# A change to a kernel

A Trainium2 kernel in raw Bass. Each change is traced through the code before it is run; then its result is given, and at the end why.

## The inputs

From the reference program:

~~~python
kernel_name = 'mk_recurrent_d2_jaxref_r4_2cc86b'
~~~

The reference program's inputs, by name, type and shape:

~~~text
L0_attn_hidden: float32 [8, 512, 256]
L0_attn_W_in: float32 [1024, 256]
L0_attn_conv_w: float32 [512, 1, 4]
L0_attn_conv_b: float32 [512]
L0_attn_Wx: float32 [96, 512]
L0_attn_Wdt: float32 [512, 64]
L0_attn_bdt: float32 [512]
L0_attn_A_log: float32 [512, 16]
L0_attn_D: float32 [512]
L0_attn_conv_w_b: float32 [512, 1, 4]
L0_attn_conv_b_b: float32 [512]
L0_attn_Wx_b: float32 [96, 512]
L0_attn_Wdt_b: float32 [512, 64]
L0_attn_bdt_b: float32 [512]
L0_attn_A_b_log: float32 [512, 16]
L0_attn_D_b: float32 [512]
L0_attn_W_out: float32 [256, 512]
L0_ffn_Wr: float32 [8, 256]
L0_ffn_br: float32 [8]
L0_ffn_Wl1: float32 [8, 256, 1024]
L0_ffn_bl1: float32 [8, 1024]
L0_ffn_Wl2: float32 [8, 512, 256]
L0_ffn_bl2: float32 [8, 256]
L0_ffn_biases_N: float32 [8]
L1_attn_ln1_g: float32 [256]
L1_attn_ln1_b: float32 [256]
L1_attn_wq: float32 [256, 256]
L1_attn_wk: float32 [256, 256]
L1_attn_wv: float32 [256, 256]
L1_attn_wo: float32 [256, 256]
L1_attn_ln2_g: float32 [256]
L1_attn_ln2_b: float32 [256]
L1_attn_cms_w1: float32 [3, 256, 1024]
L1_attn_cms_b1: float32 [3, 1024]
L1_attn_cms_w2: float32 [3, 1024, 256]
L1_attn_cms_b2: float32 [3, 256]
L1_ffn_W: float32 [256, 256]
L1_ffn_b: float32 [256]
L1_ffn_V_r: float32 [256, 32]
L1_ffn_C: float32 [256, 32]
~~~

## The kernel

This version passes the check below. Parts that the changes do not touch are left out, as marked.

~~~python
import concourse.bass as bass
from concourse import mybir
from contextlib import ExitStack
P = 128
NB, L, DM = 8, 512, 256
DI, NS, R, KC = 512, 16, 64, 4
NE, HE = 8, 512
NH, HD = 16, 16
LV, HID = 3, 1024
RX = R + 2 * NS
RC = 32
NC = L // P
TC = NB * NC
KD = DM // P
DB = DI // P
HB = HE // P
HF = DB // 2
EPS = 1e-5
RING = 2
HS = 4
TPB = -(-(2 * TC + NE - 1) // (NB * RING)) * RING
T0 = (TPB + 1) // 2
NT = TPB * NB - T0
assert NT >= 2 * TC + NE - 1
CW = 0
CB = CW + 2 * DB * KC
# ... lines 27 to 29 left out
NCOL0 = AL + 2 * DB * NS
# ... lines 31 to 35 left out
class Chain:
    def __init__(self, eng, sem, base=0):
        self.eng, self.sem, self.base, self.n = eng, sem, base, 0
    def mark(self, ins):
        self.n += 1
        ins.then_inc(self.sem, 1)
    def link(self, ins):
        self.mark(ins)
        self.eng.wait_ge(self.sem, self.base + self.n)
def apart(eng, sem):
    eng.sem_inc(sem, 1)
def bass_mamba_moe_then_linear_attention_mlp(nc, x, w_inT, w_xT, w_dtT, w_outT, cols0, rows0, w_rT, wl1, bl1c, wl2, bl2,
# ... lines 48 to 56 left out
    xnT_dram = scratch("xnT_scratch", (NB, P, KD, L))
    xg_dram = scratch("xg_scratch", (NT * P, DM))
    yg_dram = scratch("yg_scratch", (NT * P, DM))
    b_dram = scratch("b_scratch", (2, NS, L))
    s_dram = scratch("s_scratch", (NB, P, NC, DM))
# ... lines 62 to 64 left out
    with ctx:
        def sb(name, shape, dt=f32, where=ctx):
            return where.enter_context(nc.sbuf_tensor(name, shape, dt))
        def sem(name):
            return ctx.enter_context(nc.semaphore(name))
# ... lines 70 to 72 left out
        idle = sem("idle")
# ... lines 74 to 77 left out
        def s0(name, shape, dt=f32):
            return sb(name, shape, dt, lay0)
        w_in = s0("w_in", [P, KD, 2 * DI])
        w_x = s0("w_x", [P, 2, DB, P])
        w_dt = s0("w_dt", [P, 2, DI])
        w_out = s0("w_out", [P, DB, DM])
        cols = s0("cols", [P, NCOL0])
        held = s0("held", [P, TC * DM])
# ... lines 86 to 88 left out
        N_W1, N_W2, N_YA = KD * 2 * HE, HB * DM, NC * DI
        assert RING * (N_W1 + N_W2) + N_YA <= TC * DM
        w_sem = sem("weights_in")
        N_W = 6
        placed, zeroed, grouped = sem("placed"), sem("zeroed"), [sem("grouped_early"), sem("grouped_late")]
        EARLY = 22
        layR = ExitStack()
        with layR:
            def sr(name, shape, dt=f32):
                return sb(name, shape, dt, layR)
            xaT = [sr(f"xaT{i}", [P, KD, L]) for i in range(2)]
# ... lines 100 to 119 left out
            wr_in = sem("routing_in")
            xa_in = [sem(f"xa_in{b}") for b in range(NB)]
            g0, gz, v0 = sem("routing_consts"), sem("zero_tile"), sem("routing_chain")
            var0, std0, xa_ready, aT_ps, aT_ready, aT_out = (sem(n) for n in ("var0", "std0", "xa_ready", "aT_ps", "aT_ready", "aT_out"))
            sc_ps, shift, exped, chosen, cnt_ps = (sem(n) for n in ("sc_ps", "shift", "exped", "chosen", "cnt_ps"))
            aT_outs = [sem("aT_out0"), sem("aT_out1")]
# ... lines 126 to 128 left out
            def _(sp):
                for b in range(NB):
# ... lines 131 to 137 left out
                for i in range(TPB):
                    if i < NB:
# ... lines 140 to 148 left out
                for q in aT_outs:
                    sp.wait_ge(q, 16 * NB // 2)
                sp.wait_ge(zeroed, 16 * TPB)
            @blockR.gpsimd
            def _(pool):
                def step(ins):
                    count[0] += 1
                    ins.then_inc(g0, 1)
# ... lines 157 to 159 left out
                step(nc.gpsimd.memset(w_x[:, :, :, RX:], 0.0))
                step(nc.gpsimd.memset(w_dt[R:, :, :], 0.0))
                step(nc.gpsimd.memset(ident[:, :], 0.0))
                step(nc.gpsimd.affine_select(out=ident[:, :], in_=ident[:, :], compare_op=ALU.not_equal, fill=1.0, base=0,
                                             pattern=[[-1, P]], channel_multiplier=1))
                step(nc.gpsimd.memset(ones[:, :], 1.0))
                step(nc.gpsimd.affine_select(out=before[:, :], in_=ones[:, :], compare_op=ALU.is_gt, fill=0.0, base=0,
                                             pattern=[[1, P]], channel_multiplier=-1))
                for t, by, n in ((iota_e, 1, NE), (iota_c, P, TC), (iota_t, 1, NT)):
                    step(nc.gpsimd.iota(t[:, :], pattern=[[by, n]], base=0, channel_multiplier=0,
                                        allow_small_or_imprecise_dtypes=True))
            @blockR.scalar
            def _(act):
                for b in range(NB):
                    act.wait_ge(var0, b + 1)
                    nc.scalar.activation(sd[:, NC * b:NC * (b + 1)], rs[:, NC * b:NC * (b + 1)], ACT.Sqrt).then_inc(std0, 1)
                    for k in range(KD):
# ... lines 177 to 179 left out
                        nc.scalar.activation(xaT[b % 2][:, k, :], bankR[2 * (b % 2) + k][:, :], ACT.Copy).then_inc(aT_ready, 1)
# ... lines 181 to 183 left out
            def _(dve):
# ... lines 185 to 187 left out
                for b in range(NB):
# ... lines 189 to 196 left out
                    nc.vector.tensor_scalar(rs[:, cs[0]:cs[-1] + 1], mv[:, cs[0]:cs[-1] + 1, 1], EPS, None, ALU.add).then_inc(var0, 1)
# ... lines 198 to 209 left out
                tt(sc[:, :, :], bankR[7][:, 0:TC * NE].rearrange("p (c e) -> p c e", e=NE), over_chunks(rows[:, 0, :]), ALU.add)
                tt(sb_[:, :, :], sc[:, :, :], over_chunks(rows[:, 1, :]), ALU.add)
# ... lines 212 to 222 left out
                nc.vector.tensor_tensor(ms[:, :, :], m0[:, :, :], m1[:, :, :], ALU.add).then_inc(chosen, 1)
# ... lines 224 to 226 left out
                for e in range(NE):
                    last = nc.vector.tensor_tensor_scan(cum[:, :, e], ones[:, 0:TC], tmp[:, :, e], 0.0, ALU.mult, ALU.add)
# ... lines 229 to 233 left out
                ch.link(nc.vector.tensor_tensor_scan(ends[:, :, 0], ones[:, 0:NE], ntl[:, :, 0], 0.0, ALU.mult, ALU.add))
# ... lines 235 to 237 left out
                tt(cum[:, :, :], cum[:, :, :], bankR[5][:, 0:TC * NE].rearrange("p (c e) -> p c e", e=NE), ALU.add)
                tt(cum[:, :, :], cum[:, :, :], base[:, :, 0].rearrange("p (c e) -> p c e", c=1).broadcast_to(whole), ALU.add)
# ... lines 240 to 262 left out
            def _(pe):
# ... lines 264 to 272 left out
                for b in range(NB):
# ... lines 274 to 286 left out
        with lay0:
            one_row = s0("one_row", [1, P])
            xnT = s0("xnT", [P, KD, L])
            xpad = s0("xpad", [P, DB, L + 2 * (KC - 1)])
            zs = s0("zs", [P, DB, L])
            xc = [s0(f"xc{i}", [P, DB, L]) for i in range(2)]
            dt = [s0(f"dt{i}", [P, DB, L]) for i in range(2)]
            u = [s0(f"u{i}", [P, DB, L]) for i in range(2)]
            xdT = s0("xdT", [P, L])
            ct = [s0(f"ct{i}", [P, NC, NS]) for i in range(2)]
            bb = [s0(f"bb{i}", [P, 2, L]) for i in range(2)]
# ... lines 298 to 303 stand in the diff
            w2 = [part(RING * N_W1 + i * N_W2, N_W2, DM) for i in range(RING)]
            b1 = [s0(f"b1_{i}", [P, 2 * HB]) for i in range(RING)]
            b2 = [s0(f"b2_{i}", [1, DM]) for i in range(RING)]
            xg = [s0(f"xg{i}", [P, DM]) for i in range(RING)]
# ... lines 308 to 314 stand in the diff
            prep = ps("prep", [P, 512], lay0)
            setup_v, setup_g, setup_a, taps_ready = sem("setup_v"), sem("setup_g"), sem("setup_a"), sem("taps_ready")
            xnT_in, p_ps, p_used = sem("xnT_in"), sem("prep_ps"), sem("prep_used")
            xc_ready = sem("xc_ready")
# ... lines 319 to 325 stand in the diff
            xgT_ps, xgT_ready, a_ps, b_ps, sa_ready, hE_ready, l2_ps, yg_ready = (
                sem(n) for n in ("xgT_ps", "xgT_ready", "a_ps", "b_ps", "sa_ready", "hE_ready", "l2_ps", "yg_ready"))
            PREP = {s: [] for s in range(2 * NS)}
            for k, s in enumerate((0, 1, 6, 7)):
                PREP[s].append(("proj", k))
            for k, s in enumerate((2, 4, 8, 10)):
                PREP[s].append(("conv", k))
            PREP[10].append(("silu", 0))
            PREP[12].append(("xd", 0))
# ... lines 335 to 339 left out
            USES = [(what, k) for s in range(2 * NS) for what, k in PREP[s] if what not in ("silu", "soft")]
            N_USE = len(USES)
            def use_of(what, k, unit):
                return N_USE * unit + USES.index((what, k))
            def soft(eng, d, unit, quarter):
# ... lines 345 to 347 left out
                if quarter < 2:
                    eng.tensor_tensor(dt[d][:, h, :], dt[d][:, h, :], u[d][:, h, :], ALU.add).then_inc(dt_sum, 1)
# ... lines 350 to 352 left out
            def tile_pieces(d):
                out = {s: [] for s in range(2 * NS)}
# ... lines 355 to 358 left out
            NONE = {s: [] for s in range(2 * NS)}
            def units(b, last):
                for d in range(2):
                    yield d, 2 * b + d, tile_pieces(d) if d == 1 or later(b) else NONE, not (last and d == 1)
            def batches(eng, body):
                body(0, False)
                with eng.Fori(0, NB - 2) as b:
                    body(b + 1, False)
                body(NB - 1, True)
            def unit_is_first(unit):
                return not later(unit)
            def later(number):
                return not (isinstance(number, int) and number == 0)
            block = lay0.enter_context(nc.Block())
            @block.sync
            def _(sp):
                def load_tile(t, i):
# ... lines 376 to 379 left out
                    sp.dma_start(w2[r][:, :, :], wl2[e].rearrange("(k p) d -> p k d", p=P)).then_inc(e_in[r], 16)
# ... lines 381 to 384 left out
                def store_b(d, unit):
                    sp.wait_ge(p_used, use_of("xd", 0, unit) + 1)
                    sp.dma_start(b_dram[d], xdT[R:R + NS, :]).then_inc(b_stored, 16)
# ... lines 388 to 398 left out
                def body(b, last):
                    for d, unit, tiles, more in units(b, last):
                        for n in range(NS):
                            if n == 4 and d == 0 and not last:
                                sp.wait_ge(p_used, use_of("proj", DB - 1, unit + 1) + 1)
                                sp.dma_start(xnT[:, :, :], xnT_dram[b + 1]).then_inc(xnT_in, 16)
                            if n == NS - 2 and unit_is_first(unit):
# ... lines 406 to 411 left out
                            if n == NS - 2 and d == 0 and later(b):
# ... lines 413 to 421 left out
                            if n % 2 == 0:
                                p = n // 2 + 3
                                if p < NS // 2 or more:
                                    sp.wait_ge(dBu_ready, NS * unit + n + 4)
                                    load_pair(d if p < NS // 2 else 1 - d, p % (NS // 2))
                batches(sp, body)
                sp.wait_ge(so_ready, 2 * NB)
                sp.dma_start(s_dram[NB - 1], so[:, :, :]).then_inc(so_stored, 16)
                sp.wait_ge(so_stored, 16 * (NB + 1))
# ... lines 431 to 433 left out
            def _(pool):
# ... lines 435 to 442 left out
                for c in range(TC - EARLY, TC):
                    group(c, grouped[0])
                def state(d, unit, n):
                    step = NS * unit + n
                    if n == 0:
                        pool.wait_ge(u_ready, 2 * unit + 2)
                    if n % 2 == 0:
                        pool.wait_ge(bb_in[n // 2 % 2], 16 * (4 * unit + n // 4 + 1))
                    if later(unit) or n >= HS:
# ... lines 452 to 460 stand in the diff
                            if n >= NS - 3 and more:
# ... lines 462 to 474 stand in the diff
                      .then_inc(so_ready, 1)
                def prepare(what, k, d, unit, b=0, first=False):
                    if what not in ("silu", "soft"):
                        use = use_of(what, k, unit)
                        act.wait_ge(p_ps, use + 1)
                    if what == "proj":
                        if d == 1 and k == 0 and later(b):
                            act.wait_ge(y_ready, b)
                        if d == 0:
                            nc.scalar.activation(xpad[:, k, KC - 1:KC - 1 + L], prep[:, :], ACT.Copy).then_inc(p_used, 1)
                        else:
                            nc.scalar.activation(zs[:, k, :], prep[:, :], ACT.Copy).then_inc(p_used, 1)
                    elif what == "conv":
                        if k == 0 and d == 0 and not (isinstance(unit, int) and unit < 2):
                            act.wait_ge(y_read, DB * (unit - 1))
                        nc.scalar.activation(xc[d][:, k, :], prep[:, :], ACT.Identity,
                                             bias=cols[:, CB + DB * d + k:CB + DB * d + k + 1]).then_inc(p_used, 1)
                    elif what == "silu":
                        act.wait_ge(p_used, use_of("conv", DB - 1, unit) + 1)
# ... lines 494 to 496 left out
                    elif what == "xd":
                        if not first:
                            act.wait_ge(b_stored, 16 * unit)
                        nc.scalar.activation(xdT[:, :], prep[:, :], ACT.Copy).then_inc(p_used, 1)
                    elif what == "c":
                        turned_c = prep[:, :].rearrange("p (c n) -> p c n", n=P)[:, :, R + NS:RX]
                        nc.scalar.activation(ct[d][:, :, :], turned_c, ACT.Copy)\
                          .then_inc(p_used, 1)
                    elif what == "dt":
                        if k == 0 and not (isinstance(unit, int) and unit < 2):
                            act.wait_ge(dBu_ready, NS * (unit - 1))
                        bias = cols[:, BD + DB * d + k:BD + DB * d + k + 1]
                        nc.scalar.activation(dt[d][:, k, :], prep[:, :], ACT.Relu, bias=bias)
                        nc.scalar.activation(u[d][:, k, :], prep[:, :], ACT.Abs, bias=bias).then_inc(p_used, 1)
                        act.wait_ge(p_used, use + 1)
                        nc.scalar.activation(u[d][:, k, :], u[d][:, k, :], ACT.Exp, scale=-1.0).then_inc(a_chain, 1)
# ... lines 513 to 515 left out
                def decay(d, unit, n, j):
                    step = NS * unit + n
                    if n == 0 and j == 0:
                        act.wait_ge(dt_sum, 2 * unit + 2)
                    act.wait_ge(scan_done, 2 * step + j + 1)
                    for k in range(HF * j, HF * j + HF):
                        at = AL + (d * DB + k) * NS + n
                        if d == 0:
                            dst, src = dA[j][:, k % HF, 1:], dt[d][:, k, 1:]
                        else:
# ... lines 526 to 531 stand in the diff
                        act.wait_ge(xgT_ps, t + 1)
                        nc.scalar.activation(xgT[:, :, :], moe[:, 0:DM].rearrange("p (k t) -> p k t", t=P), ACT.Copy)\
                          .then_inc(xgT_ready, 1)
                    elif piece == "a":
                        act.wait_ge(a_ps, t + 1)
                        for m in range(HB):
                            last = nc.scalar.activation(sa[:, m, :], moe[:, m * P:(m + 1) * P], ACT.Silu, bias=b1[r][:, m:m + 1])
                        last.then_inc(sa_ready, 1)
                    elif piece == "down":
                        act.wait_ge(l2_ps, t + 1)
                        act.wait_ge(y_st[r], 16 * (TPB // RING * b + i // RING + 1))
                        nc.scalar.activation(yg[r][:, :], moe[:, 0:DM], ACT.Copy).then_inc(yg_ready, 1)
                def body(b, last):
                    for d, unit, tiles, more in units(b, last):
# ... lines 546 to 551 stand in the diff
                                    decay(1 - d, unit + 1, n + 3 - NS, j)
                                for piece, i in tiles[s]:
                                    tile(piece, b, i)
                                if more:
                                    for what, k in PREP[s]:
                                        prepare(what, k, 1 - d, unit + 1, b)
                                if d == 0 and s in OUT and later(b):
                                    if OUT[s] == 0:
                                        act.wait_ge(so_stored, 16 * b)
                                    output(b - 1, OUT[s], prep)
                for s in range(2 * NS):
                    for what, k in PREP[s]:
                        prepare(what, k, 0, 0, 0, True)
                act.wait_ge(setup_v, 1)
                for n in range(3):
                    for j in range(2):
                        decay(0, 0, n, j)
                batches(act, body)
                act.wait_ge(so_stored, 16 * NB)
                for h, src in enumerate((prep, moe)):
                    output(NB - 1, h, src)
            @block.vector
# ... lines 574 to 581 stand in the diff
                dve.wait_ge(setup_a, 1)
                a_cols = cols[:, AL:AL + 2 * DB * NS]
                nc.vector.tensor_scalar(a_cols, a_cols, -1.0, None, ALU.mult).then_inc(setup_v, 1)
                def scan(d, unit, n, j):
                    step = NS * unit + n
                    dve.wait_ge(dA_ready, 2 * step + j + 1)
                    if j == 0:
                        dve.wait_ge(dBu_ready, step + 1)
                    h = hs[n % HS][:, HF * j:HF * j + HF, :].rearrange("p k l -> p (k l)")
                    decay = dA[j][:, :, :].rearrange("p k l -> p (k l)")
                    if d == 1:
                        h = h[:, ::-1]
                    nc.vector.tensor_tensor_scan(h, decay, h, 0.0, ALU.mult, ALU.add).then_inc(scan_done, 1)
                def weigh(d, unit, n, c):
                    step = NS * unit + n
                    if n == 0 and c == 0:
                        dve.wait_ge(p_used, use_of("c", 0, unit) + 1)
                    dve.wait_ge(hT_ready, 4 * step + c + 1)
                    if n == 0:
                        ins = nc.vector.tensor_scalar(yacc[:, c, :], hT[c % 2][:, :], ct[d][:, c, n:n + 1], None, ALU.mult)
# ... lines 602 to 614 stand in the diff
                def finish(d, unit, b):
                    dst = ysum if d == 0 else xc[1]
                    if d == 0 and later(b):
                        dve.wait_ge(o_ps, 2 * b)
                    for k in range(DB):
                        dve.wait_ge(yb_ps, DB * unit + k + 1)
                        nc.vector.scalar_tensor_tensor(
                            out=dst[:, k, :], in0=xc[d][:, k, :], scalar=cols[:, SD + DB * d + k:SD + DB * d + k + 1],
                            in1=hT[k % 2][:, :], op0=ALU.mult, op1=ALU.add).then_inc(y_read, 1)
# ... lines 624 to 626 left out
                    Chain(dve, y_chain, b).link(nc.vector.tensor_tensor(ysum[:, :, :], ysum[:, :, :], xc[1][:, :, :], ALU.add))
                    nc.vector.scalar_tensor_tensor(out=ysum[:, :, :], in0=ysum[:, :, :], scalar=0.5, in1=zs[:, :, :],
                                                   op0=ALU.mult, op1=ALU.mult).then_inc(y_ready, 1)
                def body(b, last):
                    for d, unit, tiles, more in units(b, last):
                        for n in range(NS):
                            for j in range(2):
                                if n + 2 < NS:
                                    scan(d, unit, n + 2, j)
                                elif more:
                                    scan(1 - d, unit + 1, n + 2 - NS, j)
# ... lines 638 to 644 stand in the diff
                    soft(dve, 0, 0, quarter)
                for n in range(2):
                    for j in range(2):
                        scan(0, 0, n, j)
                dve.wait_ge(grouped[0], 16 * 2 * EARLY)
                batches(dve, body)
            @block.tensor
            def _(pe):
                mm = nc.tensor.matmul
                pe.wait_ge(w_sem, 16 * N_W)
                pe.wait_ge(setup_g, 1)
                def prepare(what, k, d, unit, b, first=False):
                    if what in ("silu", "soft"):
                        return
                    use = use_of(what, k, unit)
                    if what == "proj" and k == 0 and d == 0:
                        pe.wait_ge(xnT_in, 16 * (b + 1))
                    if not (first and use == 0):
                        pe.wait_ge(p_used, use)
                    if what == "proj":
# ... lines 665 to 667 left out
                        for j in range(KD):
                            last = mm(prep[:, :], w_in[:, j, at:at + P], xnT[:, j, :], start=(j == 0), stop=(j == KD - 1))
                    elif what == "conv":
                        if first and k == 0:
                            pe.wait_ge(taps_ready, 2 * DB * KC)
                        for t in range(KC):
                            at = t if d == 0 else 2 * (KC - 1) - t
                            last = mm(prep[:, :], taps[:, (d * DB + k) * KC + t, :], xpad[:, k, at:at + L], start=(t == 0), stop=(t == KC - 1))
                    elif what == "xd":
                        pe.wait_ge(xc_ready, unit + 1)
                        for j in range(DB):
                            last = mm(prep[:, :], w_x[:, d, j, :], xc[d][:, j, :], start=(j == 0), stop=(j == DB - 1))
# ... lines 680 to 682 left out
                    elif what == "dt":
                        last = mm(prep[:, :], w_dt[:, d, k * P:(k + 1) * P], xdT[:, :], start=True, stop=True)
                    last.then_inc(p_ps, 1)
                def output(h, dst):
                    for c in range(2 * h, 2 * h + 2):
                        for k in range(DB):
                            last = mm(dst[:, DM * (c % 2):DM * (c % 2 + 1)], ysum[:, k, c * P:(c + 1) * P],
                                      w_out[:, k, :], start=(k == 0), stop=(k == DB - 1))
                    last.then_inc(o_ps, 1)
                def turn(unit, n, c):
# ... lines 693 to 699 stand in the diff
                def tile(piece, b, i):
                    t, r = TPB * b + i, i % RING
                    if piece == "x":
                        pe.wait_ge(e_in[r], 80 * (TPB // RING * b + i // RING + 1))
                        pe.wait_ge(yg_ready, t + 1)
                        for k in range(KD):
                            last = nc.tensor.transpose(moe[:, k * P:(k + 1) * P], xg[r][:, k * P:(k + 1) * P], ident[:, :])
                        last.then_inc(xgT_ps, 1)
                    elif piece in ("a", "b"):
                        if piece == "a":
                            pe.wait_ge(xgT_ready, t + 1)
                        else:
                            pe.wait_ge(sa_ready, t + 1)
                        at = 0 if piece == "a" else HB
                        for m in range(HB):
                            for k in range(KD):
                                last = mm(moe[:, m * P:(m + 1) * P], w1[r][:, k, (at + m) * P:(at + m + 1) * P], xgT[:, k, :],
                                          start=(k == 0), stop=(k == KD - 1))
                        last.then_inc(a_ps if piece == "a" else b_ps, 1)
# ... lines 719 to 725 stand in the diff
                        for n in range(NS):
                            for j in range(2):
                                s = 2 * n + j
                                for c in (2 * j, 2 * j + 1):
                                    if n == 0 and j == 0 and later(unit):
                                        pe.wait_ge(y_read, DB * (unit - 1) + c + 3)
                                    turn(unit, n, c)
                                for piece, i in tiles[s]:
                                    tile(piece, b, i)
                                if more:
                                    for what, k in PREP[s]:
                                        prepare(what, k, 1 - d, unit + 1, b + d)
                                if d == 0 and s in OUT and later(b):
                                    if OUT[s] == 0:
                                        pe.wait_ge(y_ready, b)
                                        pe.wait_ge(p_used, N_USE * (unit + 2))
                                    else:
                                        pe.wait_ge(so_ready, 2 * b - 1)
# ... lines 744 to 750 stand in the diff
                                last = nc.tensor.transpose(hT[k % 2][:, c * P:(c + 1) * P], yacc[:, c, k * P:(k + 1) * P], ident[:, :])
                            last.then_inc(yb_ps, 1)
                for s in range(2 * NS):
                    for what, k in PREP[s]:
                        prepare(what, k, 0, 0, 0, True)
                batches(pe, body)
                pe.wait_ge(y_ready, NB)
                pe.wait_ge(p_used, 2 * NB * N_USE)
                pe.wait_ge(yg_ready, NT + 1)
                for h, dst in enumerate((prep, moe)):
                    output(h, dst)
        lay1 = ExitStack()
        with lay1:
# ... lines 764 to 788 left out
            xmT = s1("xmT", [P, KD, L])
            hT = s1("hT", [P, KD, L])
            qT = s1("qT", [P, KD, L])
            kT = [s1(f"kT{i}", [P, KD, L]) for i in range(2)]
# ... lines 793 to 796 left out
            yT = s1("yT", [P, KD, L])
            fT = s1("fT", [RC, L])
            mT = [s1(f"mT{lv}", [P, KD, L]) for lv in range(LV)]
            gl = [s1(f"gl{i}", [P, L]) for i in range(2)]
# ... lines 801 to 807 left out
            wa_sem, wc_sem, set1_g = sem("attention_weights_in"), sem("cms_weights_in"), sem("set1_g")
            xs_in, head_read, o_ready, o_stored, l_used = (sem(n) for n in ("xs_in", "head_read", "o_ready", "o_stored", "l_used"))
            cur_ready, y_in, moe_sum, moe_tanh = (sem(n) for n in ("cur_ready", "y_in", "moe_sum", "moe_tanh"))
            chain1, chain2, var1, std1, n1_ready = (sem(n) for n in ("stage1_chain", "stage2_chain", "var1", "std1", "n1_ready"))
            bT_ps, bT_ready, qk_ps, q_ready, kv_ps, kv_ready = (sem(n) for n in ("bT_ps", "bT_ready", "qk_ps", "q_ready", "kv_ps", "kv_ready"))
            f_ps, f_ready, g_ps, g_sum, g_tanh = (sem(n) for n in ("f_ps", "f_ready", "g_ps", "g_sum", "g_tanh"))
            s_ps, sm_ready, m_ps, m_ready, y_ps, yt_ready = (sem(n) for n in ("s_ps", "sm_ready", "m_ps", "m_ready", "y_ps", "yt_ready"))
            yT_ps, yT_ready, wo_ps, n2_ready = (sem(n) for n in ("yT_ps", "yT_ready", "wo_ps", "n2_ready"))
            t2_ps, m_in, h_ps, gl_ready, l_ps, l_ready = (sem(n) for n in ("t2_ps", "m_in", "h_ps", "gl_ready", "l_ps", "l_ready"))
            N_WA, N_WC = 7, 2
            BESIDE = {n: [] for n in range(LV * HM)}
            BESIDE[0].append(("moe", 0))
# ... lines 820 to 836 left out
            def all_batches(eng, run):
                run(0, None)
                with eng.Fori(0, NB - 1) as i:
                    run(i + 1, i)
                run(None, NB - 1)
# ... lines 842 to 844 left out
            def _(sp):
# ... lines 846 to 853 left out
                for dst, src in ((wqkv_sb, wqkv), (wo_sb, wo), (wf_sb, w_fT), (vr_sb, v_r)):
                    sp.dma_start(dst[:, :, :], src.rearrange("(k p) m -> p k m", p=P)).then_inc(wa_sem, 16)
# ... lines 856 to 859 left out
                for dst, src in ((cms1_sb, cms1), (cms2_sb, cms2)):
                    sp.dma_start(dst[:, :, :, :], src.rearrange("l (k p) m -> p l k m", p=P)).then_inc(wc_sem, 16)
                sp.wait_ge(head_read, 1)
                load(1)
                with sp.Fori(0, NB - 2) as b:
# ... lines 865 to 867 left out
                store(NB - 2)
                store(NB - 1)
                sp.wait_ge(o_stored, 16 * (NB + 1))
            @block1.gpsimd
            def _(pool):
                def step(ins):
                    count[0] += 1
                    ins.then_inc(set1_g, 1)
                    pool.wait_ge(set1_g, count[0])
                def gather(b):
# ... lines 878 to 880 left out
                    for c in range(NC):
                        for k, dst in enumerate((ya, yb)):
                            nc.gpsimd.indirect_dma_start(
                                out=dst[:, c, :], out_offset=None, in_=yg_dram,
# ... lines 885 to 887 left out
                for t in (mask, hmask, par):
                    step(nc.gpsimd.memset(t[:], 1.0))
                step(nc.gpsimd.affine_select(out=mask[:, :, :], in_=mask[:, :, :], compare_op=ALU.is_ge, fill=0.0, base=0,
# ... lines 891 to 893 left out
                step(nc.gpsimd.affine_select(out=heads, in_=heads, compare_op=ALU.is_ge, fill=0.0, base=0, pattern=hp,
                                             channel_multiplier=1))
                step(nc.gpsimd.affine_select(out=heads, in_=heads, compare_op=ALU.is_ge, fill=0.0, base=HD - 1,
                                             pattern=[[0, KD], [HD, P // HD], [0, HD]], channel_multiplier=-1))
                odd = hmask[:, 0, :].rearrange("p (h o e) -> p o h e", o=2, e=HD)
                for o in range(2):
                    step(nc.gpsimd.tensor_tensor(par[:, o:o + 1], odd[:, o, 0, 0:1], odd[:, o, 1, 0:1], ALU.add))
                    for h in range(2, P // HD // 2):
                        step(nc.gpsimd.tensor_tensor(par[:, o:o + 1], par[:, o:o + 1], odd[:, o, h, 0:1], ALU.add))
                with pool.Fori(0, NB - 1) as b:
# ... lines 904 to 908 left out
            def _(act):
# ... lines 910 to 912 left out
                def stage1(a, piece, c):
                    if piece == "moe":
                        act.wait_ge(moe_sum, a + 1)
                        nc.scalar.activation(th[:, :, :], xh[:, :, :], ACT.Tanh, scale=0.5).then_inc(moe_tanh, 1)
# ... lines 917 to 919 left out
                    elif piece == "x":
                        for k in range(KD):
                            act.wait_ge(bT_ps, 4 * a + k + 1)
                            nc.scalar.activation(hT[:, k, :], bank[k][:, :], ACT.Identity, bias=col(O1 + k), scale=col(G1 + k))\
                              .then_inc(bT_ready, 1)
                        for k in range(KD):
                            act.wait_ge(bT_ps, 4 * a + KD + k + 1)
                            nc.scalar.activation(xmT[:, k, :], bank[2 + k][:, :], ACT.Copy).then_inc(bT_ready, 1)
                    elif piece == "q":
                        for k in range(KD):
                            act.wait_ge(qk_ps, 4 * a + k + 1)
                            nc.scalar.activation(qT[:, k, :], bank[k][:, :], ACT.Copy).then_inc(q_ready, 1)
                    elif piece == "k":
                        for k in range(KD):
# ... lines 934 to 936 left out
                            for o in range(2):
                                nc.scalar.activation(kT[o][:, k, :], bank[2 + k][:, :], ACT.Copy, scale=par[:, o:o + 1])\
                                  .then_inc(q_ready, 1)
                    elif piece == "f":
                        act.wait_ge(f_ps, a + 1)
                        nc.scalar.activation(fT[:, :], bank[0][0:RC, :], ACT.Copy).then_inc(f_ready, 1)
                    elif piece == "silu":
                        act.wait_ge(g_sum, a + 1)
                        nc.scalar.activation(th[:, :, :], gt[:, :, :], ACT.Tanh, scale=0.5).then_inc(g_tanh, 1)
                    elif piece == "state":
                        act.wait_ge(y_ps, NC * a + c + 1)
                        nc.scalar.activation(yt[:, c, :], bank[2][:, 0:DM], ACT.Copy).then_inc(yt_ready, 1)
                    elif piece == "yT":
                        for k in range(KD):
                            act.wait_ge(yT_ps, KD * a + k + 1)
                            nc.scalar.activation(yT[:, k, :], bank[k][:, :], ACT.Copy).then_inc(yT_ready, 1)
                    elif piece == "t2":
                        for k in range(KD):
                            act.wait_ge(t2_ps, KD * a + k + 1)
                            nc.scalar.activation(mT[0][:, k, :], bank[k][:, :], ACT.Identity, bias=col(O2 + k), scale=col(G2 + k))\
# ... lines 957 to 968 left out
            def _(dve):
                dve.wait_ge(wa_sem, 16 * N_WA)
                dve.sem_inc(l_used, 1)
                def norm_head(src, ch):
# ... lines 973 to 979 left out
                    nc.vector.tensor_scalar(rs1[:, :], mv1[:, :, 1], EPS, None, ALU.add).then_inc(var1, 1)
                def norm_tail(dst, src, a, nth, ch):
                    dve.wait_ge(std1, 3 * a + nth + 1)
                    ch.link(nc.vector.reciprocal(rs1[:, :], sd1[:, :]))
                    for c in range(NC):
                        last = nc.vector.tensor_scalar(dst[:, c, :], src[:, c, :], mv1[:, c, 0:1], rs1[:, c:c + 1],
# ... lines 986 to 991 left out
                def stage1(a, piece, c, ch):
                    if piece == "moe":
# ... lines 994 to 996 left out
                        for c in range(NC):
                            ch.link(nc.vector.tensor_scalar(xh[:, c, :], ya[:, c, :], share[:, 0, bass.ds(NC * a + c, 1)], None, ALU.mult))
                            last = nc.vector.scalar_tensor_tensor(out=xh[:, c, :], in0=yb[:, c, :], scalar=share[:, 1, bass.ds(NC * a + c, 1)],
                                                                  in1=xh[:, c, :], op0=ALU.mult, op1=ALU.add)
# ... lines 1001 to 1003 left out
                        ch.link(nc.vector.scalar_tensor_tensor(out=xh[:, :, :], in0=th[:, :, :], scalar=1.0, in1=xh[:, :, :],
                                                               op0=ALU.add, op1=ALU.mult))
                        ch.link(nc.vector.scalar_tensor_tensor(out=xh[:, :, :], in0=xh[:, :, :], scalar=0.5, in1=s_in[:, :, :],
                                                               op0=ALU.mult, op1=ALU.mult))
                        nc.vector.tensor_tensor(x1s[:, :, :], xin[:, :, :], xh[:, :, :], ALU.add).then_inc(head_read, 1)
# ... lines 1009 to 1020 left out
                    elif piece == "gate":
                        for h in range(2):
                            dve.wait_ge(g_ps, 2 * a + h + 1)
                            last = nc.vector.tensor_tensor(gt[:, pair(h), :], wide(1 + h), rows_sb[:, 0:1, :].broadcast_to([P, 2, DM]),
                                                           ALU.add)
# ... lines 1026 to 1042 left out
                    elif piece == "silu":
                        dve.wait_ge(g_tanh, a + 1)
                        ch.link(nc.vector.scalar_tensor_tensor(out=gt[:, :, :], in0=th[:, :, :], scalar=1.0, in1=gt[:, :, :],
                                                               op0=ALU.add, op1=ALU.mult))
                    elif piece == "wo":
                        for h in range(2):
                            dve.wait_ge(wo_ps, 2 * a + h + 1)
                            last = nc.vector.tensor_tensor(xm[:, pair(h), :], xm[:, pair(h), :], wide(2 + h), ALU.add)
                        ch.link(last)
                        norm_head(xm, ch)
                    elif piece == "norm2":
                        norm_tail(xh, xm, a, 2, ch).then_inc(n2_ready, 1)
                        dve.wait_ge(n2_ready, a + 1)
                        ch.link(nc.vector.tensor_tensor(xm[:, :, :], xm[:, :, :], rows_sb[:, 1:2, :].broadcast_to([P, NC, DM]), ALU.add))
                        ch.link(nc.vector.scalar_tensor_tensor(out=xm[:, :, :], in0=xm[:, :, :], scalar=0.5, in1=gt[:, :, :],
                                                               op0=ALU.mult, op1=ALU.mult))
                        ch.link(nc.vector.tensor_tensor(x1s[:, :, :], x1s[:, :, :], xm[:, :, :], ALU.add))
                def run(a, m):
# ... lines 1061 to 1063 left out
                    if m is not None:
# ... lines 1065 to 1072 left out
                        nc.vector.tensor_tensor(ot[:, :, :], ot[:, :, :], xo[:, :, :], ALU.add).then_inc(o_ready, 1)
# ... lines 1074 to 1082 left out
            def _(pe):
                mm = nc.tensor.matmul
# ... lines 1085 to 1090 left out
                def scores(a, c, rs):
# ... lines 1092 to 1095 left out
                    for h in range(4):
                        k, o = h // 2, h % 2
                        for r in rs:
                            last = mm(bank[r % 2][:, h * P:(h + 1) * P], kT[o][32 * r:32 * r + 32, k, cs], qT[32 * r:32 * r + 32, k, cs],
# ... lines 1100 to 1102 left out
                def values(a, c, rs):
                    for r in rs:
                        pe.wait_ge(sm_ready, 4 * NC * a + 4 * c + r + 1)
                        for h in range(4):
                            head = 8 * (h // 2) + 2 * r + h % 2
                            last = mm(bank[2][:, head * HD:(head + 1) * HD], sm[:, r, h, :], kv[:, c, DM + head * HD:DM + (head + 1) * HD],
                                      start=(c == 0 and r == 0 and h == 0), stop=(r == 3 and h == 3), skip_group_check=True)
                    return last
                def stage1(a, piece, c):
# ... lines 1112 to 1115 left out
                    elif piece in ("q", "k"):
                        at = 0 if piece == "q" else 2
                        pe.wait_ge(bT_ready, 4 * a + 2 + at)
                        for m in range(at, at + KD):
                            for k in range(KD):
                                last = mm(bank[m][:, :], wqkv_sb[:, k, m * P:(m + 1) * P], hT[:, k, :], start=(k == 0), stop=(k == KD - 1))
                            last.then_inc(qk_ps, 1)
                    elif piece in ("kv01", "kv23"):
                        pe.wait_ge(q_ready, 6 * a + (2 if piece == "kv01" else 6))
                        for c in (0, 1) if piece == "kv01" else (2, 3):
                            for k in range(KD):
                                last = mm(bank[c][:, :], hT[:, k, c * P:(c + 1) * P], wqkv_sb[:, k, DM:], start=(k == 0), stop=(k == KD - 1))
                            last.then_inc(kv_ps, 1)
                    elif piece == "f":
                        pe.wait_ge(kv_ready, NC * a + 1)
                        for k in range(KD):
                            last = mm(bank[0][0:RC, :], vr_sb[:, k, :], xmT[:, k, :], start=(k == 0), stop=(k == KD - 1))
                        last.then_inc(f_ps, 1)
                    elif piece == "gate":
                        pe.wait_ge(f_ready, a + 1)
                        pe.wait_ge(kv_ready, NC * a + 4)
                        for c in range(NC):
                            dst = bank[1 + c // 2][:, DM * (c % 2):DM * (c % 2 + 1)]
                            for k in range(KD):
                                mm(dst, xmT[:, k, c * P:(c + 1) * P], wf_sb[:, k, :], start=(k == 0), stop=False)
                            last = mm(dst, fT[:, c * P:(c + 1) * P], cf_sb[:, :], start=False, stop=True)
# ... lines 1142 to 1146 left out
                    elif piece == "intra":
                        scores(a, c, (2, 3))
                        if c >= 1:
                            pe.wait_ge(yt_ready, NC * a + c)
                            pe.wait_ge(m_ready, (NC - 1) * a + c)
                            for k in range(KD):
                                mm(bank[2][:, k * P:(k + 1) * P], qT[:, k, c * P:(c + 1) * P], Ms[:, k, :], start=(k == 0), stop=False,
                                   skip_group_check=True)
                        values(a, c, (0, 1))
                    elif piece == "state":
                        values(a, c, (2, 3)).then_inc(y_ps, 1)
                        if c < NC - 1:
                            for k in range(KD):
                                last = mm(bank[3][:, k * P:(k + 1) * P], kv[:, c, k * P:(k + 1) * P],
# ... lines 1161 to 1167 left out
                    elif piece == "wo":
                        pe.wait_ge(yT_ready, KD * a + KD)
                        for c in range(NC):
                            for k in range(KD):
                                last = mm(bank[2 + c // 2][:, DM * (c % 2):DM * (c % 2 + 1)], yT[:, k, c * P:(c + 1) * P], wo_sb[:, k, :],
# ... lines 1173 to 1178 left out
                def up(m, lv, h):
# ... lines 1180 to 1183 left out
                    for k in range(KD):
                        last = mm(bank[4 + h % 2][:, :], cms1_sb[:, lv, k, h * P:(h + 1) * P], mT[lv][:, k, :],
                                  start=(k == 0), stop=(k == KD - 1))
                    last.then_inc(h_ps, 1)
                def down(m, lv, h):
# ... lines 1189 to 1191 left out
                    if lv < LV - 1:
                        for k in range(KD):
                            last = mm(bank[6 + k][:, :], cms2_sb[:, lv, h, k * P:(k + 1) * P], gl[h % 2][:, :],
# ... lines 1195 to 1197 left out
                    else:
                        for c in range(NC):
                            last = mm(bank[6 + c // 2][:, DM * (c % 2):DM * (c % 2 + 1)], gl[h % 2][:, c * P:(c + 1) * P],
# ... lines 1201 to 1222 left out
                with pe.Fori(0, NB - 1) as i:
                    run(i + 1, i)
                run(None, NB - 1)
def kernel(**inputs):
# ... lines 1227 to 1236 left out
    cols0 = _np.concatenate(
        [w[:, 0, :].reshape(DB, P, KC).transpose(1, 0, 2).reshape(P, -1) for w in pair("conv_w", "conv_w_b")]
# ... lines 1239 to 1241 left out
        + [v.reshape(DB, P, NS).transpose(1, 0, 2).reshape(P, -1) for v in pair("A_log", "A_b_log")], axis=1)
    cols1 = _np.concatenate([columns(a[f1[0] + n]) for n in ("ln1_g", "ln1_b", "ln2_g", "ln2_b", "cms_b1", "cms_b2")], axis=1)
    arrays = {
# ... lines 1245 to 1248 left out
        "bl1c": a[f0[1] + "bl1"].reshape(NE, 2 * HB, P).transpose(0, 2, 1), "wl2": a[f0[1] + "Wl2"], "bl2": a[f0[1] + "bl2"],
# ... lines 1250 to 1257 left out
    args.append(nc.dram_tensor("out", (NB, L, DM), _mybir.dt.float32, kind="ExternalOutput").ap())
# ... lines 1259 to 1261 left out
~~~

## The check

Each version is built for the chip and then run in the instruction-level simulator with its race detector on. The run must end, and the outputs must be finite and agree with the reference within bounds. A version can fail by a data race, a semaphore race, a deadlock, NaN or inf, wrong values, a read of memory that it has not written, or a refusal by the build. The simulator fills memory that was never written with NaN and refuses most reads of bytes that still belong to an earlier tile. The race detector takes semaphore waits and drains, with what follows from them, as order. Queue order serves between TensorE's matmuls and transposes, except in the row-tile case below; on another engine it does not order a compute instruction's write after an earlier compute instruction's read, whatever the distance. It also counts as data races, when nothing orders them, two engines on one PSUM bank and 32-partition quadrant, reads included; two matmuls from different row tiles of one tiling mode into one bank and quadrant; and two Pool instructions in which different Q7 cores both read or both write the same 16 partitions, the cores being counted from each operand's start partition. A wait on an engine's compute instruction covers its earlier compute instructions. Most reads of SBUF or PSUM bytes last written under another tensor's name are refused, padding included.

## Change 1, to the kernel above

~~~diff
--- before.py
+++ after.py
@@ -298,6 +298,7 @@
             taps = s0("taps", [P, 2 * DB * KC, P])
             hs = [s0(f"hs{i}", [P, DB, L]) for i in range(HS)]
             yacc = part(RING * (N_W1 + N_W2), N_YA, DI)
+            sT = [s0(f"sT{i}", [P, DI]) for i in range(2)]
             ysum = s0("ysum", [P, DB, L])
             so = s0("so", [P, NC, DM])
             w1 = [part(i * N_W1, N_W1, 2 * HE) for i in range(RING)]
@@ -308,7 +309,6 @@
             yg = [s0(f"yg{i}", [P, DM]) for i in range(RING)]
             xgT = s0("xgT", [P, KD, P])
             sa = s0("sa", [P, HB, P])
-            hE = s0("hE", [P, HB, P])
             dA = [ps(f"dA{j}", [P, HF, L], lay0) for j in range(2)]
             hT = [ps(f"hT{i}", [P, DI], lay0) for i in range(2)]
             moe = ps("moe", [P, 512], lay0)
@@ -319,7 +319,9 @@
             b_stored, bb_in = sem("b_stored"), [sem("bb_in0"), sem("bb_in1")]
             a_chain, sp_done, dt_sum, u_ready = sem("a_chain"), sem("sp_done"), sem("dt_sum"), sem("u_ready")
             dA_ready, dBu_ready, scan_done = sem("dA_ready"), sem("dBu_ready"), sem("scan_done")
-            hT_ready, hT_used, yb_ps = sem("hT_ready"), sem("hT_used"), sem("yb_ps")
+            hT_ready, yb_ps, edges = sem("hT_ready"), sem("yb_ps"), sem("xpad_edges")
+            weighed, scaled, added = sem("weighed"), sem("scaled"), sem("added")
+            VC = NC - 1
             y_read, y_chain, y_ready, o_ps, so_ready, so_stored = (sem(n) for n in ("y_read", "y_chain", "y_ready", "o_ps", "so_ready", "so_stored"))
             e_in = [sem(f"expert_in{i}") for i in range(RING)]
             y_st = [sem(f"yg_stored{i}") for i in range(RING)]
@@ -452,9 +454,16 @@
                         pool.wait_ge(hT_ready, NC * (step - HS + 1))
                     row = bb[n // 2 % 2][:, n % 2:n % 2 + 1, :].broadcast_to([P, DB, L])
                     nc.gpsimd.tensor_tensor(hs[n % HS][:, :, :], u[d][:, :, :], row, ALU.mult).then_inc(dBu_ready, 1)
+                def add(unit, n):
+                    pool.wait_ge(scaled, NS * unit + n + 1)
+                    nc.gpsimd.tensor_tensor(yacc[:, VC, :], yacc[:, VC, :], sT[n % 2][:, :], ALU.add).then_inc(added, 1)
                 def body(b, last):
                     for d, unit, _, more in units(b, last):
                         for n in range(NS):
+                            if n > HS:
+                                add(unit, n - HS)
+                            elif n < HS and later(unit):
+                                add(unit - 1, n + NS - HS)
                             state(d, unit, n)
                             if not later(unit) and n < TC - EARLY:
                                 group(n, grouped[1])
@@ -462,13 +471,15 @@
                                 for quarter in ((0,), (1,), (2, 3))[n - (NS - 3)]:
                                     soft(pool, 1 - d, unit + 1, quarter)
                 batches(pool, body)
+                for n in range(NS - HS, NS):
+                    add(2 * NB - 1, n)
             @block.scalar
             def _(act):
                 act.wait_ge(w_sem, 16 * N_W)
                 a_cols = cols[:, AL:AL + 2 * DB * NS]
                 nc.scalar.activation(a_cols, a_cols, ACT.Exp).then_inc(setup_a, 1)
                 act.sem_inc(yg_ready, 1)
-                act.wait_ge(hT_used, 2)
+                act.wait_ge(edges, 2)
                 def output(b, h, src):
                     act.wait_ge(o_ps, 2 * b + h + 1)
                     nc.scalar.activation(so[:, 2 * h:2 * h + 2, :], src[:, :].rearrange("p (c d) -> p c d", d=DM), ACT.Copy)\
@@ -526,6 +537,21 @@
                             dst, src = dA[j][:, HF - 1 - k % HF, 1:], dt[d][:, k, :][:, ::-1][:, 1:]
                         last = nc.scalar.activation(dst, src, ACT.Exp, scale=cols[:, at:at + 1])
                     last.then_inc(dA_ready, 1)
+                def scale(d, unit, n):
+                    step = NS * unit + n
+                    act.wait_ge(hT_ready, 4 * step + NC)
+                    if n == 0:
+                        act.wait_ge(p_used, use_of("c", 0, unit) + 1)
+                        if later(unit):
+                            act.wait_ge(yb_ps, DB * unit)
+                        dst = yacc[:, VC, :]
+                    else:
+                        if n >= 3:
+                            act.wait_ge(added, (NS - 1) * unit + n - 2)
+                        elif later(unit):
+                            act.wait_ge(added, (NS - 1) * unit)
+                        dst = sT[n % 2][:, :]
+                    nc.scalar.activation(dst, hT[VC % 2][:, :], ACT.Copy, scale=ct[d][:, VC, n:n + 1]).then_inc(scaled, 1)
                 def tile(piece, b, i):
                     t, r = TPB * b + i, i % RING
                     if piece == "x":
@@ -546,6 +572,8 @@
                         for n in range(NS):
                             for j in range(2):
                                 s = 2 * n + j
+                                if j == 1:
+                                    scale(d, unit, n)
                                 if n + 3 < NS:
                                     decay(d, unit, n + 3, j)
                                 elif more:
@@ -574,8 +602,8 @@
             def _(dve):
                 for j in range(2):
                     nc.vector.memset(dA[j][:, :, :], 0.0).then_inc(scan_done, 1)
-                nc.vector.memset(xpad[:, :, 0:KC - 1], 0.0).then_inc(hT_used, 1)
-                nc.vector.memset(xpad[:, :, KC - 1 + L:], 0.0).then_inc(hT_used, 1)
+                nc.vector.memset(xpad[:, :, 0:KC - 1], 0.0).then_inc(edges, 1)
+                nc.vector.memset(xpad[:, :, KC - 1 + L:], 0.0).then_inc(edges, 1)
                 dve.wait_ge(w_sem, 16 * N_W)
                 for i in range(2 * DB * KC):
                     nc.vector.tensor_scalar(taps[:, i, :], ident[:, :], cols[:, CW + i:CW + i + 1], None, ALU.mult).then_inc(taps_ready, 1)
@@ -602,13 +630,13 @@
                     else:
                         ins = nc.vector.scalar_tensor_tensor(out=yacc[:, c, :], in0=hT[c % 2][:, :], scalar=ct[d][:, c, n:n + 1],
                                                              in1=yacc[:, c, :], op0=ALU.mult, op1=ALU.add)
-                    ins.then_inc(hT_used, 1)
+                    ins.then_inc(weighed, 1)
                 def gate(b, i):
                     t, r = TPB * b + i, i % RING
                     dve.wait_ge(sa_ready, t + 1)
                     dve.wait_ge(b_ps, t + 1)
                     for m in range(HB):
-                        last = nc.vector.scalar_tensor_tensor(out=hE[:, m, :], in0=moe[:, m * P:(m + 1) * P],
+                        last = nc.vector.scalar_tensor_tensor(out=sa[:, m, :], in0=moe[:, m * P:(m + 1) * P],
                                                               scalar=b1[r][:, HB + m:HB + m + 1], in1=sa[:, m, :],
                                                               op0=ALU.add, op1=ALU.mult)
                     last.then_inc(hE_ready, 1)
@@ -638,7 +666,7 @@
                                 for piece, i in tiles[2 * n + j]:
                                     if piece == "gate":
                                         gate(b, i)
-                                for c in (2 * j, 2 * j + 1):
+                                for c in ((0, 1), (2,))[j]:
                                     weigh(d, unit, n, c)
                         finish(d, unit, b)
                 for quarter in range(4):
@@ -693,7 +721,11 @@
                     step = NS * unit + n
                     if c == 0:
                         pe.wait_ge(scan_done, 2 * step + 4)
-                    pe.wait_ge(hT_used, 4 * step + c + 1)
+                    if later(step) or c >= 2:
+                        if c == 1:
+                            pe.wait_ge(scaled, step)
+                        else:
+                            pe.wait_ge(weighed, VC * step + (0, 0, 1, 2)[c])
                     for k in range(DB):
                         last = nc.tensor.transpose(hT[c % 2][:, k * P:(k + 1) * P], hs[n % HS][:, k, c * P:(c + 1) * P], ident[:, :])
                     last.then_inc(hT_ready, 1)
@@ -719,7 +751,7 @@
                     elif piece == "down":
                         pe.wait_ge(hE_ready, t + 1)
                         for m in range(HB):
-                            mm(moe[:, 0:DM], hE[:, m, :], w2[r][:, m, :], start=(m == 0), stop=False)
+                            mm(moe[:, 0:DM], sa[:, m, :], w2[r][:, m, :], start=(m == 0), stop=False)
                         mm(moe[:, 0:DM], one_row[:, :], b2[r][:, :], start=False, stop=True).then_inc(l2_ps, 1)
                 def body(b, last_batch):
                     for d, unit, tiles, more in units(b, last_batch):
@@ -744,7 +776,9 @@
                                     output(OUT[s], prep)
                         for k in range(DB):
                             if k == 0:
-                                pe.wait_ge(hT_used, 4 * NS * (unit + 1) + 2)
+                                pe.wait_ge(weighed, VC * NS * (unit + 1))
+                                pe.wait_ge(scaled, NS * (unit + 1))
+                                pe.wait_ge(added, (NS - 1) * (unit + 1))
                             if k >= 2:
                                 pe.wait_ge(y_read, DB * unit + k - 1)
                             for c in range(NC):
~~~

### Trace

1. Hunks in order.
 - Hunk 1 adds `sT`, two SBUF tiles [128, 512] fp32 (2048 bytes per partition each).
 - Hunk 2 drops `hE` (2048 bytes per partition).
 - Hunk 3 replaces `hT_used` by `edges`, `weighed`, `scaled`, `added`, and sets VC = 3.
 - Hunk 4 adds Pool `add`, which does `yacc[:, 3, :] += sT[n % 2]`, called at loop positions n > 4 and n < 4.
 - Hunk 5 adds four tail adds, and ACT waits on `edges` instead.
 - Hunks 6 and 7 add ACT `scale`, which reads hT[1] and writes yacc[:, 3, :] for n = 0, else sT[n % 2]. It is called at j == 1.
 - Hunk 8 moves the xpad memset increments to `edges`.
 - Hunk 9 makes `weigh` increment `weighed`, and `gate` write into `sa` in place.
 - Hunk 10 makes DVE weigh chunks 0, 1, 2 only.
 - Hunk 11 gives `turn` new waits.
 - Hunk 12 makes `down` read `sa`.
 - Hunk 13 makes the PE unit tail wait on `weighed`, `scaled` and `added`.

2. Space: growth is 4096 - 2048 = 2048 bytes. The printed lay0 tensors can be summed in bytes:
 - w_in 8192, w_x 4096, w_dt 4096, w_out 4096, held 32768, one_row 512, xnT 4096, xpad 8288, zs 8192;
 - xc, dt and u 49152, xdT 2048, ct 512, bb 8192, taps 16384, hs 32768, sT 4096, ysum 8192, so 4096;
 - b1 64, b2 2048, xg 2048, yg 2048, xgT 1024, sa 2048.
 These come to 209056, and cols adds roughly 800. Against about 212992 usable, near 3 KiB remains for the small tensors on left-out lines 70 to 88. Those lines are unseen, so no failure can be shown here.

3. Are the hT banks safe in `turn`? Each hT tile fills one 2 KiB bank.
 - c = 0 waits `weighed` >= 3*step, so chunk 2 of the previous step has left hT[0].
 - c = 1 waits `scaled` >= step, so ACT has left hT[1].
 - c = 2 waits 3*step + 1, which is chunk 0 of this step; c = 3 waits 3*step + 2, which is chunk 1.
 - At step 0, c = 0 and 1 wait on nothing new and nothing in this block has used the banks.
 ACT reads hT[1] only after `hT_ready` 4*step + 4. This closes on `pe.wait_ge(weighed, VC * step + (0, 0, 1, 2)[c])` and its `scaled` partner.

4. At the unit end PE transposes yacc into hT, waiting for 48*(unit+1) `weighed`, 16*(unit+1) `scaled` and 15*(unit+1) `added`. Fifteen adds per unit exist: n = 1..11 at positions 5..15 and n = 12..15 at positions 0..3 of the next unit. Position 4 issues none, and the tail loop serves the last unit. The counts agree.

5. Does `scale` overwrite anything live?
 - For n = 0 it waits `yb_ps` >= DB*unit, so PE has read the old yacc.
 - For n = 3 it waits `added` >= 15*unit + 1, so add(1) has released sT[1]; at n = 15 it needs 13 adds, and sT[1] was last read by add(13).
 - n = 1 and 2 wait 15*unit in later units, and nothing used sT before them in unit 0.
 In unit 0 yacc[:, 3, :] lies in `held`, which the grouping DMAs read. ACT does not wait `grouped[0]` itself. However, its `hT_ready` 4 needs turn c = 3, which needs `weighed` 2, and DVE weighs only after `dve.wait_ge(grouped[0], 16 * 2 * EARLY)`.

6. ct[d] is read by ACT and rewritten two units later by ACT piece "c". PE has by then waited on all `scaled`, and ACT waits `p_ps`. Ordered.

7. Can the crossing deadlock? In unit 0, scale(15) needs add(13), at position 1 of the next unit, after state(next, 0). DVE already needs state(next, 0) for its scan at position 14. Add(13) needs scale(14), which needs add(12), at position 0, which needs scale(13). PE's tail needs add(15), at position 3, which needs scale(15) and no later PE work: state(next, 2) needs only turn 14. No cycle appears.

8. `gate` in place: each element of `sa` is read and written by one instruction, after `sa_ready`. PE reads `sa` after `hE_ready`; ACT refills it after `a_ps` of the next tile, which follows the down matmuls in PE program order. This is safe. The `edges` wait of 2 matches its two memsets.

9. The new Pool accumulation is the remaining place. `nc.gpsimd.tensor_tensor(yacc[:, VC, :], yacc[:, VC, :], sT[n % 2][:, :], ALU.add)` reads and writes the same 2 KiB every time. What orders add(n+1) after add(n)? Its only own wait is `pool.wait_ge(scaled, NS * unit + n + 1)`; nothing on Pool waits `added`.
 Middle trip, unit 0: add(6) stands at position 10 and add(7) at position 11, with state(10) between. Add(7) waits `scaled` 8, which is scale(7). Scale(7) waits `added` 7 - 2 = 5, so it covers add(5) and not add(6).

10. Could another chain cover add(6)? A wait on state(10) or any later compute instruction on Pool would.
 - Scale(7) follows decay(10, 0) on ACT, which waits `scan_done` 21. Less the two memsets that is 19 scans, up to scan(9, 0), which needs state(9). State(9) precedes add(6).
 - Scale(7)'s `hT_ready` needs turn 7, whose scans and weighs reach at most scan(9) as well.
 - State(10) waits `hT_ready` 4*(10 - 4 + 1) = 28, turn 6, which needs scans far behind. Its `bb_in` wait follows a load gated by `dBu_ready` 8, state(7).
 - `soft` runs only at positions 13 to 15, so its unseen waits do not stand here.
 No chain reaches add(6).

11. Does Pool queue order suffice? The check says that outside TensorE queue order does not order a write after an earlier read at any distance. Add(6) reads yacc[:, 3, :] and add(7) writes it. The Trainium skill's GPSIMD page says completion gates only what waits on the semaphore and does not hold back the next Pool instruction. Its proved stale read concerns a different core's partitions, while here each core meets its own; the Trainium skill does not say that one core's write lands before its next read. DVE's `weigh` escapes this because PE's `turn` waits `weighed` and returns `hT_ready`; the Pool adds have no such return within one step.

12. Weighing: banks, slots, counts and progress hold. The in-place adds on Pool, n to n+1, lack any semaphore order, from the first pair add(1), add(2) in unit 0. That is met on every schedule, since it rests on the missing wait and not on timing. The forecast is a data race on yacc chunk 3 between consecutive Pool adds. The remaining doubt is whether the detector treats two Pool instructions on identical partitions as ordered; if it does, the version would probably pass.

Verdict before the run: it fails with a data race (chance of passing: 27 in 100).

### Result

The version failed with a data race.

~~~text
RaceCondition: Single-core race (core 0)
READ(held) without proper synchronization with prior op WRITE(held) which is Pool instruction #76, but this READ is only synchronized with Pool instructions through #73.
Prior Instruction I-1984 :  PL TensorTensor wait:S[scaled]>=2 out=[dt.float32@held_set+7680:[[8192, 128], [1, 512]]] in=[dt.float32@held_set+7680:[[8192, 128], [1, 512]], dt.float32@sT1_set:[[512, 128], [1, 512]]] op=AluOpType.add  update:S[added]++1
Current Instruction I-1994 :  PL TensorTensor wait:S[scaled]>=3 out=[dt.float32@held_set+7680:[[8192, 128], [1, 512]]] in=[dt.float32@held_set+7680:[[8192, 128], [1, 512]], dt.float32@sT0_set:[[512, 128], [1, 512]]] op=AluOpType.add  update:S[added]++1
~~~

## Why change 1 failed

Another version passed the same check. Against the failing version:

~~~diff
--- before.py
+++ after.py
@@ -456,6 +456,8 @@
                     nc.gpsimd.tensor_tensor(hs[n % HS][:, :, :], u[d][:, :, :], row, ALU.mult).then_inc(dBu_ready, 1)
                 def add(unit, n):
                     pool.wait_ge(scaled, NS * unit + n + 1)
+                    if n >= 2:
+                        pool.wait_ge(added, (NS - 1) * unit + n - 1)
                     nc.gpsimd.tensor_tensor(yacc[:, VC, :], yacc[:, VC, :], sT[n % 2][:, :], ALU.add).then_inc(added, 1)
                 def body(b, last):
                     for d, unit, _, more in units(b, last):
~~~

The cause is `add`. Its instruction reads and rewrites `yacc[:, VC, :]`, but its only wait is `pool.wait_ge(scaled, NS * unit + n + 1)`, a count from ACT. In unit 0, add(1) waits `scaled` 2 and add(2) waits `scaled` 3; these are I-1984 and I-1994, both at held+7680 (6144 + 3 × 512).

The third increment is scale(2), and in unit 0 `scale` waits `added` only from n = 3. Before it, ACT's decay(5, 0) waits `scan_done` 11: two memsets and nine scans, hence state(4). That is likely #73, with group(4)'s two DMAs before add(1), #76; the group lines are not printed.

The rule, from the check and the message: the race detector does not take Pool queue order as ordering a later Pool read after an earlier Pool write; a wait or an explicit drain must cover it.

The added `if n >= 2` and `pool.wait_ge(added, (NS - 1) * unit + n - 1)` make add(2) wait for add(1)'s completion, which is a cure. For n = 1, `scaled` covers scale(0), whose `yb_ps` wait, in later units, follows PE's wait on all `added`.

Harm on a chip is not settled. Both operands have the same partitions, so each Q7 core meets its own bytes, and the GPSIMD page proves staleness only across cores; completion there means landed data, and add(2) did not wait for add(1)'s.

The trace in hindsight. Steps 9 and 10 decided it: nothing on Pool waits `added`, and no other chain reaches the preceding add. Step 12 named the reported pair, add(1) and add(2).

Step 7 is false in "Add(13) needs scale(14), which needs add(12), at position 0, which needs scale(13)". Add(13) waits 14 increments of `scaled`, so it needs scale(13), which waits `added` 11, add(11); add(12) needs scale(12). Progress still holds.

Step 2 rested on left-out lines; the program was built, which settles space. The result also settles step 12's doubt: the detector does not treat Pool instructions on identical partitions as ordered.

To carry over. When an accumulation moves to Pool as back-to-back in-place adds, check that each add waits, directly or through another engine, on an increment of the preceding add or of a later Pool compute instruction, or that an explicit drain stands between them. A wait on another engine's count covers the preceding add only if that engine has first waited, directly or through other engines, for that add or for a later Pool compute instruction, which ACT had not done before scale(2) here.
